# A change to a kernel

A Trainium2 kernel in raw Bass. Each change is traced through the code before it is run; then its result is given, and at the end why.

## The inputs

The reference program's inputs, by name, type and shape:

~~~text
x: float32 [16, 256, 256]
cond_1024: float32 [16, 256]
fside_BxS_0: float32 [16, 256]
mask_BxS_bk0: bool [16, 256]
L0_cond_ada_w: float32 [256, 1536]
L0_cond_ada_b: float32 [1536]
L0_cond_ssm_w1: float32 [256, 256]
L0_cond_ssm_b1: float32 [256]
L0_cond_ssm_w2: float32 [256, 256]
L0_cond_ssm_b2: float32 [256]
L0_cond_ff_w1: float32 [256, 512]
L0_cond_ff_b1: float32 [512]
L0_cond_ff_w2: float32 [512, 256]
L0_cond_ff_b2: float32 [256]
L1_cond_W_mod: float32 [256, 1536]
L1_cond_b_mod: float32 [1536]
L1_cond_W_qkv: float32 [256, 3072]
L1_cond_W_out: float32 [1024, 256]
L1_cond_b_out: float32 [256]
L1_cond_W1: float32 [256, 1024]
L1_cond_b1: float32 [1024]
L1_cond_W2: float32 [1024, 256]
L1_cond_b2: float32 [256]
L2_cond_ada_w: float32 [256, 768]
L2_cond_ada_b: float32 [768]
L2_cond_ssm_w1: float32 [256, 256]
L2_cond_ssm_b1: float32 [256]
L2_cond_ssm_w2: float32 [256, 256]
L2_cond_ssm_b2: float32 [256]
L2_cond_bwd_w1: float32 [256, 256]
L2_cond_bwd_b1: float32 [256]
L2_cond_bwd_w2: float32 [256, 256]
L2_cond_bwd_b2: float32 [256]
L2_cond_ffada_w: float32 [256, 768]
L2_cond_ffada_b: float32 [768]
L2_cond_ff_w1: float32 [256, 512]
L2_cond_ff_b1: float32 [512]
L2_cond_ff_w2: float32 [512, 256]
L2_cond_ff_b2: float32 [256]
L3_cond_Wq: float32 [256, 256]
L3_cond_bq: float32 [256]
L3_cond_Wk: float32 [256, 256]
L3_cond_bk: float32 [256]
L3_cond_Wv: float32 [256, 256]
L3_cond_bv: float32 [256]
L3_cond_W1: float32 [256, 1024]
L3_cond_b1: float32 [1024]
L3_cond_W2: float32 [1024, 256]
L3_cond_b2: float32 [256]
L3_cond_Wc: float32 [512, 1536]
L3_cond_bc: float32 [1536]
L3_cond_ln1_g: float32 [256]
L3_cond_ln1_b: float32 [256]
L3_cond_ln2_g: float32 [256]
L3_cond_ln2_b: float32 [256]
~~~

## The kernel

This version passes the check below. Parts that the changes do not touch are left out, as marked.

~~~python
from contextlib import ExitStack
import concourse.bass as bass
from concourse import mybir
ALU = mybir.AluOpType
ACT = mybir.ActivationFunctionType
F32 = mybir.dt.float32
F32R = mybir.dt.float32r
I32 = mybir.dt.int32
U8 = mybir.dt.uint8
AX_X = mybir.AxisListType.X
P = 128
BATCH, SEQ, D = 16, 256, 256
TPB = SEQ // P
DC = D // P
# ... lines 15 to 18 left out
GB = 2
GROUPS = BATCH // GB
GW = GB * SEQ
NPH = 8
L1_ATTN, L2_SSM, L3_ATTN, L3_FF = 2, 4, 6, 7
HID = {0: 256, 1: 512, 3: 1024, 4: 512, 5: 512, 7: 1024}
ACTF = {0: ACT.Gelu, 1: ACT.Gelu_apprx_tanh, 3: ACT.Gelu, 4: ACT.Gelu, 5: ACT.Gelu_apprx_tanh, 7: ACT.Gelu}
EPS = [1e-6, 1e-6, 1e-5, 1e-5, 1e-6, 1e-6, 1e-5, 1e-5]
def bass_cond_blocks(nc, t, out):
# ... lines 28 to 42 left out
    SLICES = [1] + [GROUPS if p - 1 in HID else BATCH for p in range(1, NPH)]
    SLICE_BASE = [sum(SLICES[:p]) for p in range(NPH + 1)]
# ... lines 45 to 55 left out
    VEC_SRC, BIAS_AT, LN_AT = [], {}, {}
    def vec_rows(src):
        at = sum(v.shape[0] // P for v in VEC_SRC)
# ... lines 59 to 65 left out
    NVEC = sum(v.shape[0] // P for v in VEC_SRC)
    NC = BATCH * DC
    def before(per):
        return [sum(per(q) for q in range(p)) for p in range(NPH + 1)]
    CHUNK_BASE = before(lambda q: GROUPS * HID[q] // P if q in HID else 0)
    GROUP_BASE = before(lambda q: GROUPS if q in HID else 0)
    gate_scratch = nc.dram_tensor("gate_scratch", (NPH, BATCH, 2 * D), F32).ap()
    ctx = ExitStack()
    with ctx:
        def sb(name, shape, dt=F32, scope=ctx):
            return scope.enter_context(nc.sbuf_tensor(name, shape, dt))
        def sem(name):
            return ctx.enter_context(nc.semaphore(name))
# ... lines 79 to 81 left out
        vecs = sb("vecs", [P, NVEC])
        ident = sb("ident", [P, P])
        maski = sb("maski", [P, BATCH * TPB], I32)
        spacer = sb("spacer", [P, 8])
# ... lines 86 to 90 left out
        mhalf = sb("mhalf", [P, TPB])
# ... lines 92 to 96 left out
        adaw = [sb("adaw0", [P, kcs[0], widths[0]], scope=pro)]
        condrows = sb("condrows", [3 * NC, P], scope=pro)
        mask8 = sb("mask8", [3 * NC, P], U8, scope=pro)
        vecrows = sb("vecrows", [NVEC, P], scope=pro)
# ... lines 101 to 141 left out
        wbhi, (crow, gbrow) = weight_tile("WBhi", 4096, front_b,
                                          [("crow", [BATCH, 6 * D]),
                                           ("gbrow", [BATCH, 2 * D])])
        wblo, (abrow, b2row) = weight_tile("WBlo", 4096, front_b,
                                           [("abrow", [BATCH, 6 * D]),
                                            ("b2row", [BATCH, 2 * D])])
        WA, WB = [wahi, walo], [wbhi, wblo]
        bwdrow = sb("bwdrow", [BATCH, D])
        condT = sb("condT", [P, 2, BATCH, DC])
# ... lines 151 to 153 left out
        bank = [ctx.enter_context(nc.psum_tensor(f"bank{i}", [P, 512], F32)) for i in range(8)]
        T_BANKS = [bank[7], bank[6]]
        C_BANK = bank[6]
        def w_tiles(p):
# ... lines 158 to 160 left out
            if not W2_CHUNKS[p]:
                return v1, None
# ... lines 163 to 169 stand in the diff
        phase_end = sem("phase_end")
        gate_loaded = [sem(f"gate_loaded{i}") for i in range(2 * GB)]
        ln_stats_s = sem("ln_stats"); ln_mv = sem("ln_mv"); ln_ve = sem("ln_ve"); ln_rstd = sem("ln_rstd")
        ln_xn = sem("ln_xn"); ln_tp = sem("ln_tp"); ln_nf = sem("ln_nf"); ln_lo = sem("ln_lo")
        u_mm = sem("u_mm"); h_act = sem("h_act"); h_lo = sem("h_lo")
        w2_mm = sem("w2_mm"); y_taken = sem("y_taken"); xb_ready = sem("xb_ready");
        gelu2 = sem("gelu2"); gated2 = sem("gated2")
        x_new = sem("x_new"); x_tmp = sem("x_tmp"); x_stored = sem("x_stored")
        zeros = sem("zeros")
        proj_mm = sem("proj_mm"); proj_ev = sem("proj_ev"); qk_hi = sem("qk_hi"); qk_lo = sem("qk_lo")
        v_hi = sem("v_hi"); v_lo = sem("v_lo"); s_mm = sem("s_mm"); max_ready = sem("max_ready")
        nmax_ready = sem("nmax_ready"); pool_step = sem("pool_step"); exp_ready = sem("exp_ready"); rinv_ready = sem("rinv_ready")
        prob_ready = sem("prob_ready"); prob_ready1 = sem("prob_ready1"); pt_mm = sem("pt_mm"); pt_hi = sem("pt_hi")
        pt_lo = sem("pt_lo"); pv_mm = sem("pv_mm"); o_ev = sem("o_ev"); o_hi = sem("o_hi"); o_lo = sem("o_lo")
        out_mm = sem("out_mm"); ay_taken = sem("ay_taken"); axb_ready = sem("axb_ready")
        aupd_ready = sem("aupd_ready"); ax_new = sem("ax_new"); agate_loaded = sem("agate_loaded")
        b_q = sem("b_q"); b_k = sem("b_k"); b_v = sem("b_v")
        q_hi = sem("q_hi"); q_lo = sem("q_lo"); k_hi = sem("k_hi"); k_lo = sem("k_lo")
        ENGINES = 4
# ... lines 189 to 195 stand in the diff
            pe.matmul(dst, lhs[1], rhs[0], start=start, stop=False, skip_group_check=True)
            pe.matmul(dst, lhs[0], rhs[1], start=False, stop=False, skip_group_check=True)
            return pe.matmul(dst, lhs[0], rhs[0], start=False, stop=stop, skip_group_check=True)
        def slice_views(p, s):
            n, at, views = SLICES[p], 0, []
            for w, which, k0, m0 in PARTS[p]:
                kc, m = w.shape[0] // P, w.shape[1]
                ms = m // n
                src = w.rearrange("(k p) m -> p k m", p=P)[:, :, bass.ds(s * ms, ms)]
# ... lines 205 to 210 left out
        def weights_load(sp, p, s):
            if p < NPH:
                if p > 0:
                    sp.wait_ge(w_lo, SLICE_BASE[p] + s)
                for src, st, _, _ in slice_views(p, s):
                    sp.dma_start(st, src).then_inc(w_loaded, 16)
        def weights_hi(dve, p, s):
            if p < NPH:
                views = slice_views(p, s)
                dve.wait_ge(w_loaded, LOAD_BASE[p] + 16 * len(views) * (s + 1))
                dve.memset(spacer[:, 0:1], 0.0)
                for _, st, hi, _ in views:
                    last = dve.tensor_copy(hi, st)
                last.then_inc(w_hi, 1)
        def weights_lo(pool, p, s):
            if p < NPH:
                pool.wait_ge(w_hi, SLICE_BASE[p] + s + 1)
# ... lines 228 to 243 stand in the diff
            last.then_inc(ln_mv, 1)
            dve.wait_ge(ln_mv, u + 1)
            dve.tensor_scalar(vareps[j][:, :], meanvar[j][:, :, 1], EPS[p], None, ALU.add).then_inc(ln_ve, 1)
        def ln_rsqrt(pool, p, b, j):
            pool.wait_ge(ln_ve, p * BATCH + b + 1)
            pool.tensor_tensor(rstd[j][:, :], vareps[j][:, :], mhalf[:, :], ALU.pow).then_inc(ln_rstd, 1)
# ... lines 250 to 270 stand in the diff
                                        xn[j][:, k * D + c * P:k * D + (c + 1) * P], ident[:, :])
# ... lines 272 to 281 stand in the diff
                                          scale=mod[:, p, 0, c, bass.ds(b, 1)],
                                          bias=mod[:, p, 1, c, bass.ds(b, 1)])
            last.then_inc(ln_nf, 1)
        def ln_rest(dve, p, b, j, hi, lo):
            dve.wait_ge(ln_nf, p * BATCH + b + 1)
            dve.tensor_tensor(lo, nf[j][:, :].rearrange("p (c r) -> p c r", c=DC), hi.bitcast(F32),
                              ALU.subtract).then_inc(ln_lo, 1)
        def early(n, k):
            return isinstance(n, int) and n < k
        PHASES_OF = [[p for p in range(NPH) if COND[p][0] == m] for m in range(len(ADA))]
        STEPS = []
        for m in range(len(ADA)):
            STEPS += [("rows", m, at, min(512, widths[m] - at)) for at in range(0, widths[m], 512)]
            STEPS.append(("turn", m, 0, 0))
        TURN = [STEPS.index(("turn", m, 0, 0)) for m in range(len(ADA))]
        FIRST = TURN[0] + 1
# ... lines 298 to 306 stand in the diff
                    pe.wait_ge(ada_loaded[m], 16)
                if ADA[m][2]:
                    src = [condT[:, 1, :, c] for c in range(DC)] + [condT[:, 0, :, c] for c in range(DC)]
# ... lines 310 to 316 stand in the diff
                    for s in range(2):
# ... lines 318 to 324 stand in the diff
        def cond_step_vector(dve, k):
            def then(ins):
                c_steps[0] += 1
                ins.then_inc(c_step, 1)
                dve.wait_ge(c_step, c_steps[0])
            kind, m, at, w = STEPS[k]
            dve.wait_ge(c_mm, k + 1)
            if kind == "rows":
                if at == 0:
# ... lines 334 to 340 stand in the diff
            if L2_SSM in PHASES_OF[m]:
                then(dve.tensor_tensor(b2row[:, 0:D], b2row[:, 0:D], bwdrow[:, :], ALU.add))
            for n, p in enumerate(PHASES_OF[m]):
                ga = crow[:, COND[p][3] * D:(COND[p][3] + 1) * D]
                own = b2row[:, n * D:(n + 1) * D]
                if p == L3_FF:
                    dve.tensor_copy(gbrow[:, n * D:(n + 1) * D], own)
                else:
                    dve.tensor_tensor(gbrow[:, n * D:(n + 1) * D], ga, own, ALU.mult)
                block3 = p >= L3_ATTN
                j = p - L3_ATTN
                one = gain[:, j, :, :] if block3 else mod[:, p, 0, :, :]
                sh = be[:, j, :, :] if block3 else mod[:, p, 1, :, :]
                dve.tensor_scalar(one, turned[:, n, 0, :, :], 1.0, None, ALU.add)
                last = dve.tensor_copy(sh, turned[:, n, 1, :, :])
                if block3:
                    then(last)
                    for c in range(DC):
                        g, b = (vecs[:, LN_AT[v, j] + c:LN_AT[v, j] + c + 1] for v in "gb")
                        dve.tensor_scalar(mod[:, p, 0, c, :], gain[:, j, c, :], g, None, ALU.mult)
                        last = dve.scalar_tensor_tensor(mod[:, p, 1, c, :], gain[:, j, c, :], b, be[:, j, c, :],
                                                        ALU.mult, ALU.add)
            last.then_inc(c_done, 1)
        def cond_loads(sp, m):
            if m:
                sp.wait_ge(c_done, TURN[m - 1] + 1)
            sp.dma_start(abrow[:, 0:widths[m]], t[ADA[m][1]].partition_broadcast(BATCH)).then_inc(c_loaded, 16)
            for n, p in enumerate(PHASES_OF[m]):
                sp.dma_start(b2row[:, n * D:(n + 1) * D], t[COND[p][4]].partition_broadcast(BATCH)).then_inc(c_loaded, 16)
                if p == L2_SSM:
                    sp.dma_start(bwdrow[:, :], t["L2_cond_bwd_b2"].partition_broadcast(BATCH)).then_inc(c_loaded, 16)
        def cond_store(sp, m):
            sp.wait_ge(c_done, TURN[m] + 1)
            for n, p in enumerate(PHASES_OF[m]):
                ga = COND[p][3]
                sp.dma_start(gate_scratch[p, :, 0:D], crow[:, ga * D:(ga + 1) * D]).then_inc(c_stored, 16)
                sp.dma_start(gate_scratch[p, :, D:2 * D], gbrow[:, n * D:(n + 1) * D]).then_inc(c_stored, 16)
# ... lines 378 to 383 left out
        def cond_sync(sp, g):
# ... lines 385 to 389 left out
            if g == GROUPS - 1:
                sp.wait_ge(c_stored, 16 * STORED[-1])
        U_BANKS, Y_BANKS = bank[0:2], [bank[2:4], bank[4:6]]
        LOOK = 2
        def chunks(p):
            return HID[p] // P
# ... lines 396 to 401 left out
        def ff_hidden(pe, p, g, i, c):
            w1, _ = w_tiles(p)
            n = chunk_no(p, g, c)
            if c == 0:
                pe.wait_ge(ln_lo, p * BATCH + GB * g + GB)
            if not early(n, 2):
                pe.wait_ge(h_act, n - 1)
            for k in range(DC):
                last = split3(pe, U_BANKS[c % 2][:, :], [w[:, k, c * P:(c + 1) * P] for w in w1],
                              [m[:, k, :] for m in nT[i]], k == 0, k == DC - 1)
            last.then_inc(u_mm, 1)
        def ff_activate(act, p, g, i, c):
            n, r = chunk_no(p, g, c), ring(p, i, c)
            act.wait_ge(u_mm, n + 1)
            if not early(n, HRING):
                act.wait_ge(h_lo, n + 1 - HRING)
                act.wait_ge(w2_mm, n + 1 - HRING)
            at = BIAS_AT[p] + c
            for dst in (hf[r], hh[r]):
                last = act.activation(dst[:, :], U_BANKS[c % 2][:, :], ACTF[p], bias=vecs[:, at:at + 1])
            last.then_inc(h_act, 1)
        def ff_rest(dve, p, g, i, c):
            n, r = chunk_no(p, g, c), ring(p, i, c)
            dve.wait_ge(h_act, n + 1)
            dve.tensor_tensor(hl[r][:, :], hf[r][:, :], hh[r][:, :].bitcast(F32), ALU.subtract).then_inc(h_lo, 1)
        def ff_output(pe, p, g, i, c):
# ... lines 428 to 430 left out
            if c == 0 and not early(GROUP_BASE[p] + g, 2):
                pe.wait_ge(y_taken, GB * (GROUP_BASE[p] + g - 1))
# ... lines 433 to 443 left out
        def ff_take(dve, p, g, i):
            for j in range(GB):
                dve.wait_ge(w2_mm, chunk_no(p, g + 1, 0))
                dve.wait_ge(gate_loaded[GB * i + j], gate_count(p, g, i))
                if not early(GROUP_BASE[p] + g, 1):
                    dve.wait_ge(x_new, GB * (GROUP_BASE[p] + g))
                half = 1 if p == L3_FF else 0
                dve.tensor_tensor(rows_of(upd[:, j, :]), rows_of(Y_BANKS[i][j][:, :]), gate_row(i, j, half),
                                  ALU.add if half else ALU.mult).then_inc(y_taken, 1)
        def ff_add(dve, p, g, i):
            for j in range(GB):
                n = GB * (GROUP_BASE[p] + g) + j
                b = GB * g + j
                if p == L3_FF:
                    dve.wait_ge(gated2, n - GB * GROUP_BASE[L3_FF] + 1)
                    dve.tensor_tensor(xs(b), xs(b), act2[:, j, :], ALU.add).then_inc(x_new, 1)
                    continue
                dve.wait_ge(y_taken, n + 1)
                dve.wait_ge(xb_ready, n + 1)
                if p == L2_SSM:
                    dve.memset(spacer[:, 2 + j:3 + j], 0.0)
                    dve.tensor_copy(act2[:, j, :], xs(b))
                    dve.tensor_copy(mcur[:, j, :], maski[:, bass.ds(b * TPB, TPB)])
                    dve.tensor_tensor(upd[:, j, :], upd[:, j, :], xb[:, j, :], ALU.add).then_inc(x_tmp, 1)
                    dve.wait_ge(x_tmp, 2 * b + 1)
                    dve.memset(spacer[:, 4 + j:5 + j], 0.0)
                    for k in range(TPB):
                        last = dve.copy_predicated(act2[:, j, k * D:(k + 1) * D],
                                                   mcur[:, j, k:k + 1].to_broadcast([P, D]),
                                                   upd[:, j, k * D:(k + 1) * D])
                    last.then_inc(x_tmp, 1)
                    dve.wait_ge(x_tmp, 2 * b + 2)
                    dve.memset(spacer[:, 6 + j:7 + j], 0.0)
                    dve.tensor_copy(xs(b), act2[:, j, :]).then_inc(x_new, 1)
                else:
                    dve.tensor_tensor(xs(b), upd[:, j, :], xb[:, j, :], ALU.add).then_inc(x_new, 1)
        def ff_gelu2(act, p, g):
            for j in range(GB):
                act.wait_ge(y_taken, GB * (GROUP_BASE[p] + g) + j + 1)
                act.activation(act2[:, j, :], upd[:, j, :], ACT.Gelu).then_inc(gelu2, 1)
        def ff_gate2(pool, p, g, i):
            for j in range(GB):
                pool.wait_ge(gate_loaded[GB * i + j], gate_count(p, g, i))
                pool.wait_ge(gelu2, GB * g + j + 1)
                pool.tensor_tensor(rows_of(act2[:, j, :]), rows_of(act2[:, j, :]), gate_row(i, j, 0),
# ... lines 489 to 494 stand in the diff
            if name == "tensor":
                ln_transpose(eng, p, b, j)
# ... lines 497 to 566 stand in the diff
                            eng.wait_ge(gate_loaded[GB * i + j], gate_count(p, g, i))
                            if not early(GROUP_BASE[p] + g, 1):
# ... lines 569 to 579 stand in the diff
                        if p == 0 and g == 0 and j == 0:
                            eng.wait_ge(c_stored, 16 * STORED[0])
                        eng.dma_start(gates[:, GB * i + j, :],
                                      gate_scratch[p, bass.ds(GB * g + j, 1), :].to_broadcast([P, 2 * D])
                                      ).then_inc(gate_loaded[GB * i + j], 16)
# ... lines 585 to 591 stand in the diff
            return body
        def x_store(sp, p, g):
            for j in range(GB):
                b = GB * g + j
                sp.wait_ge(x_new, GB * (GROUP_BASE[p] + g) + j + 1)
                sp.dma_start(out[bass.ds(b, 1), :, :].rearrange("b (k p) d -> p (b k) d", p=P),
                             xs(b).rearrange("p (k d) -> p k d", k=TPB)).then_inc(x_stored, 16)
# ... lines 599 to 614 stand in the diff
                if g == 0:
                    for c in range(LOOK):
                        f = {"tensor": ff_hidden, "scalar": ff_activate, "vector": ff_rest}.get(name)
                        if f:
# ... lines 619 to 625 stand in the diff
                return
            for g in range(2):
                body(eng, p, g, g, GROUPS - 1 - g)
            with eng.Fori(1, GROUPS // 2 - 1) as pair:
                for i in range(2):
                    body(eng, p, 2 * pair + i, i, 2)
            for g in range(GROUPS - 2, GROUPS):
                body(eng, p, g, g % 2, GROUPS - 1 - g)
# ... lines 634 to 642 left out
        A = L1_ATTN
        def proj_tensor(pe, b, s):
# ... lines 645 to 649 left out
            pe.wait_ge(ln_lo, A * BATCH + own + 1)
# ... lines 651 to 669 left out
        def proj_scalar(act, b, s):
# ... lines 671 to 673 left out
            if what[0] == "qk":
                if not early(n, 2):
                    act.wait_ge(qk_lo, n - 1)
                dst = qkf[what[1] % 2]
            else:
                if not early(n, 1):
                    act.wait_ge(v_lo, n)
                dst = vf
            act.activation(dst[:, :], PROJ[PROJ_SLOTS.index(s) % 2][:, :], ACT.Copy).then_inc(proj_ev, 1)
# ... lines 683 to 818 left out
        def res_vector(dve, p, b, src, done, count, n):
            dve.wait_ge(done, count)
            dve.wait_ge(agate_loaded, 16 * (n + 1))
            row = agate[:, 0:D].unsqueeze(1).to_broadcast([P, TPB, D])
# ... lines 823 to 827 left out
            dve.tensor_tensor(xs(b), aupd[:, :], axb[:, :], ALU.add).then_inc(ax_new, 1)
        def res_gpsimd(pool, b, n):
            pool.wait_ge(agate_loaded, 16 * (n + 1))
            if not early(n, 1):
                pool.wait_ge(ax_new, n)
            row = agate[:, D:2 * D].unsqueeze(1).to_broadcast([P, TPB, D])
# ... lines 834 to 836 left out
        def gate_load(sp, p, b, n):
            if not early(n, 1):
                sp.wait_ge(ax_new, n)
# ... lines 840 to 893 left out
        def mh_vector(dve, b, first, last):
            for i, ahead, now, prev, nxt in mh_slots(b, first, last):
# ... lines 896 to 904 left out
                if i == LN_SLOT and not last:
                    ln_rest(dve, A, b + 1, 0, aT[0][:, :, :], aT[1][:, :, :])
                pt_rest(dve, now[0], i % 2, 0)
                if i == 4 and not last:
                    ln_stats(dve, A, b + 1, 0)
                if i == 3 and not first:
                    res_vector(dve, A, b - 1, YB, out_mm, PAIRS * b, b - 1)
# ... lines 912 to 917 stand in the diff
            j = (i - 3) // 2
            return PAIRS * (b if j >= 0 else b - 1) + j % PAIRS, j % 2
        def mh_gpsimd(pool, b, first, last):
            for i, ahead, now, prev, nxt in mh_slots(b, first, last):
                if i % 2 and (i > 1 or not first):
                    o_rest(pool, *mh_pair(b, i))
                mh_projected("gpsimd", pool, b, i, first, last)
                if i == 5 and not last:
                    ln_rsqrt(pool, A, b + 1, 0)
                if i == 7:
                    weights_lo(pool, A + 1, b)
# ... lines 929 to 934 stand in the diff
            gate_load(sp, A, b, b)
        def mh_start(name, eng):
            if name == "tensor":
                ln_transpose(eng, A, 0, 0)
            if name == "scalar":
                ln_modulate(eng, A, 0, 0, aT_hi)
            if name == "vector":
                eng.memset(qz[0][0][:, :].bitcast(F32), 0.0)
                eng.memset(qz[0][1][:, :].bitcast(F32), 0.0)
# ... lines 944 to 954 stand in the diff
            for h in range(2):
                if name == "tensor":
# ... lines 957 to 971 left out
        S6 = L3_ATTN
# ... lines 973 to 979 left out
        def sh_qk(pe, b, j, which):
            (w, _) = w_tiles(S6)
            pe.wait_ge(ln_lo, S6 * BATCH + b + 1)
            B, lo, s = ((QB, q_lo, b_q), (KB, k_lo, b_k))[which]
# ... lines 984 to 1054 left out
        def sh_turn(name, eng, b, i, left):
            n = 1 - i
            first = isinstance(b, int) and b == 0
# ... lines 1058 to 1079 left out
            if name == "vector":
# ... lines 1081 to 1087 left out
                weights_hi(eng, S6 + 1, b)
                if left >= 1:
                    sh_qk_lo(eng, b + 1)
                pt_rest(eng, b, 0, H0)
                if left >= 1:
                    sh_v_lo(eng, b + 1, n)
                    score_max(eng, b + 1, S1[:, :], 0, SCALE1, H0)
# ... lines 1095 to 1115 stand in the diff
                    sh_ln(name, eng, b, j)
                if b == 0:
                    if name == "tensor":
# ... lines 1119 to 1144 left out
        def program(eng, name, mh_body, signs=True):
            for p in range(NPH):
                if p == L1_ATTN:
                    if name != "sync":
                        mh_start(name, eng)
                    mh_phase(eng, mh_body)
                elif p == L3_ATTN:
# ... lines 1152 to 1167 stand in the diff
            rows = t["x"].rearrange("b (k p) d -> p (b k) d", p=P)
            xv = x[:, :].rearrange("p (n d) -> p n d", d=D)
# ... lines 1170 to 1179 stand in the diff
            program(sp, "sync", mh_sync, signs=False)
# ... lines 1181 to 1187 stand in the diff
            end_phase(act, -1)
# ... lines 1189 to 1227 stand in the diff
def kernel(**inputs):
    import numpy as _np
# ... lines 1230 to 1242 left out
~~~

## The check

Each version is built for the chip and then run in the instruction-level simulator with its race detector on. The run must end, and the outputs must be finite and agree with the reference within bounds. A version can fail by a data race, a semaphore race, a deadlock, NaN or inf, wrong values, a read of memory that it has not written, or a refusal by the build. The simulator fills memory that was never written with NaN and refuses most reads of bytes that still belong to an earlier tile. The race detector takes semaphore waits and drains, with what follows from them, as order. Queue order serves between TensorE's matmuls and transposes, except in the row-tile case below; on another engine it does not order a compute instruction's write after an earlier compute instruction's read, whatever the distance. It also counts as data races, when nothing orders them, two engines on one PSUM bank and 32-partition quadrant, reads included; two matmuls from different row tiles of one tiling mode into one bank and quadrant; and two Pool instructions in which different Q7 cores both read or both write the same 16 partitions, the cores being counted from each operand's start partition. A wait on an engine's compute instruction covers its earlier compute instructions. Most reads of SBUF or PSUM bytes last written under another tensor's name are refused, padding included.

## Change 1, to the kernel above

~~~diff
--- before.py
+++ after.py
@@ -163,7 +163,7 @@
             v2 = [w[:, n1:n1 + W2_CHUNKS[p] * D].rearrange("p (k m) -> p k m", m=D) for w in W]
             return v1, v2
         pro_loads = sem("pro_loads"); x_loaded = sem("x_loaded"); mask_rows = sem("mask_rows"); cond_tp = sem("cond_tp"); cond_cols = sem("cond_cols")
-        consts = sem("consts"); ident_zero = sem("ident_zero"); silu_ready = sem("silu_ready"); x_rest = sem("x_rest")
+        consts = sem("consts"); ident_zero = sem("ident_zero"); silu_ready = sem("silu_ready"); x_rest = sem("x_rest"); x_mid = sem("x_mid"); cond_loaded = sem("cond_loaded")
         c_loaded = sem("c_loaded"); c_mm = sem("c_mm"); c_done = sem("c_done"); c_stored = sem("c_stored")
         c_step = sem("c_step"); ada_loaded = [sem(f"ada_loaded{m}") for m in range(len(ADA))]
         w_loaded = sem("w_loaded"); w_hi = sem("w_hi"); w_lo = sem("w_lo")
@@ -189,7 +189,8 @@
         def end_phase(eng, p, signs=True):
             if signs:
                 eng.drain().then_inc(phase_end, 1)
-            eng.wait_ge(phase_end, ENGINES * (p + 2))
+            ends = 1 + sum(not chained(q + 1) for q in range(p + 1))
+            eng.wait_ge(phase_end, ENGINES * ends)
         def xs(b):
             return x[:, bass.ds(b * ROWW, ROWW)]
         def split3(pe, dst, lhs, rhs, start, stop):
@@ -228,16 +229,23 @@
                 for _, st, hi, lo in slice_views(p, s):
                     last = pool.tensor_tensor(lo, st, hi.bitcast(F32), ALU.subtract)
                 last.then_inc(w_lo, 1)
-        def sets(p):
-            return 1 if p == L1_ATTN else GB
+        def sets(p, b):
+            after_one = p == L1_ATTN + 1 and early(b, 1)
+            return 1 if p == L1_ATTN or after_one else GB
         def ln_stats(dve, p, b, j):
             u = p * BATCH + b
+            if p and early(b, 2 * GB + 2):
+                if p - 1 in HID:
+                    dve.wait_ge(x_new, GB * GROUP_BASE[p - 1] + b + 1)
+                else:
+                    dve.wait_ge(ax_new, BATCH * (p == L3_FF) + b + 1)
+                dve.memset(spacer[:, 1:2], 0.0)
             for k in range(TPB):
                 last = dve.bn_stats(stats[j][:, k, :], x[:, bass.ds(b * ROWW + k * D, D)])
             last.then_inc(ln_stats_s, 1)
             dve.wait_ge(ln_stats_s, u + 1)
-            if not early(u, sets(p)):
-                dve.wait_ge(ln_xn, u + 1 - sets(p))
+            if not early(u, sets(p, b)):
+                dve.wait_ge(ln_xn, u + 1 - sets(p, b))
             dve.memset(spacer[:, 1:2], 0.0)
             for k in range(TPB):
                 last = dve.bn_aggr(meanvar[j][:, k, :], stats[j][:, k, :])
@@ -250,21 +258,35 @@
         def ln_norm(dve, p, b, j):
             u = p * BATCH + b
             dve.wait_ge(ln_rstd, u + 1)
-            if not early(u, sets(p)):
-                dve.wait_ge(ln_tp, u + 1 - sets(p))
+            if not early(u, sets(p, b)):
+                dve.wait_ge(ln_tp, u + 1 - sets(p, b))
             for k in range(TPB):
                 last = dve.tensor_scalar(xn[j][:, k * D:(k + 1) * D], x[:, bass.ds(b * ROWW + k * D, D)],
                                          meanvar[j][:, k, 0:1], rstd[j][:, k:k + 1], ALU.subtract, ALU.mult)
             last.then_inc(ln_xn, 1)
-        def t_bank(p, j):
+        def head_norms(name, eng, p):
+            for n in heads(p):
+                if name == "gpsimd":
+                    ln_rsqrt(eng, *n)
+                else:
+                    ln_stats(eng, *n)
+            if name == "vector":
+                for n in heads(p):
+                    ln_norm(eng, *n)
+        def t_bank(p, b, j):
             if p == L1_ATTN:
                 return bank[1]
-            return T_BANKS[0] if p == 0 else T_BANKS[j]
+            return T_BANKS[0] if lone_bank(p, b) else T_BANKS[j]
+        def lone_bank(p, b):
+            return p == 0 or p == 1 and early(b, 2 * GB)
         def ln_transpose(pe, p, b, j):
             u = p * BATCH + b
             pe.wait_ge(ln_xn, u + 1)
-            pe.wait_ge(ln_nf, u if p == 0 else u + 1 - sets(p))
-            T = t_bank(p, j)
+            if not early(u, 1):
+                pe.wait_ge(ln_nf, u if p == 0 or p == 1 and early(b, 2 * GB + 1) else u + 1 - sets(p, b))
+            if p == 1 and isinstance(b, int) and b == 2 * GB + 1:
+                pe.wait_ge(c_done, len(STEPS))
+            T = t_bank(p, b, j)
             for c in range(DC):
                 for k in range(TPB):
                     last = pe.transpose(T[:, c * SEQ + k * P:c * SEQ + (k + 1) * P],
@@ -272,10 +294,10 @@
             last.then_inc(ln_tp, 1)
         def ln_modulate(act, p, b, j, hi):
             u = p * BATCH + b
-            T = t_bank(p, j)
+            T = t_bank(p, b, j)
             act.wait_ge(ln_tp, u + 1)
-            if not early(u, sets(p)):
-                act.wait_ge(ln_lo, u + 1 - sets(p))
+            if not early(u, sets(p, b)):
+                act.wait_ge(ln_lo, u + 1 - sets(p, b))
             for c in range(DC):
                 for dst in (nf[j][:, c * SEQ:(c + 1) * SEQ], hi[c]):
                     last = act.activation(dst, T[:, c * SEQ:(c + 1) * SEQ], ACT.Identity,
@@ -298,9 +320,12 @@
         STORED = [sum(2 * len(PHASES_OF[q]) for q in range(m + 1)) for m in range(len(ADA))]
         C_LOADS = [sum(1 + len(PHASES_OF[q]) + (L2_SSM in PHASES_OF[q]) for q in range(m + 1))
                    for m in range(len(ADA))]
+        def c_bank(k):
+            return (C_BANK, bank[0], bank[1])[k] if k < FIRST - 1 else C_BANK
         def cond_step_tensor(pe, k):
             kind, m, at, w = STEPS[k]
-            if k:
+            B = c_bank(k)
+            if k >= FIRST - 1:
                 pe.wait_ge(c_done, k)
             if kind == "rows":
                 if at == 0:
@@ -310,7 +335,7 @@
                 else:
                     src = [siluT[:, :, c] for c in range(DC)]
                 for c in range(kcs[m]):
-                    last = pe.matmul(C_BANK[0:BATCH, 0:w], src[c], adaw[m][:, c, at:at + w],
+                    last = pe.matmul(B[0:BATCH, 0:w], src[c], adaw[m][:, c, at:at + w],
                                      start=c == 0, stop=c == kcs[m] - 1)
             else:
                 for n, p in enumerate(PHASES_OF[m]):
@@ -318,7 +343,7 @@
                         sec = COND[p][2 - s]
                         for c in range(DC):
                             o = ((n * 2 + s) * DC + c) * BATCH
-                            last = pe.transpose(C_BANK[:, o:o + BATCH], crow[:, sec * D + c * P:sec * D + (c + 1) * P],
+                            last = pe.transpose(B[:, o:o + BATCH], crow[:, sec * D + c * P:sec * D + (c + 1) * P],
                                                 ident[0:BATCH, 0:BATCH])
             last.then_inc(c_mm, 1)
         c_steps = [0]
@@ -334,7 +359,7 @@
                     dve.wait_ge(c_loaded, 16 * C_LOADS[m])
                     if m:
                         dve.wait_ge(c_stored, 16 * STORED[m - 1])
-                dve.tensor_tensor(crow[:, at:at + w], C_BANK[0:BATCH, 0:w], abrow[:, at:at + w], ALU.add
+                dve.tensor_tensor(crow[:, at:at + w], c_bank(k)[0:BATCH, 0:w], abrow[:, at:at + w], ALU.add
                                   ).then_inc(c_done, 1)
                 return
             turned = C_BANK[:, 0:128].rearrange("p (n s c b) -> p n s c b", n=2, s=2, c=DC)
@@ -489,6 +514,12 @@
                                    ALU.mult).then_inc(gated2, 1)
         def nT_unit(i, j):
             return [m[:, :, j * SEQ:(j + 1) * SEQ] for m in nT[i]]
+        def chained(p):
+            return p in HID and p - 1 in HID
+        def at(p, g):
+            return (p + 1, g - GROUPS) if isinstance(g, int) and g >= GROUPS else (p, g)
+        def heads(p):
+            return [] if p == NPH else [(p, b, b) for b in range(1 if p == L1_ATTN else GB)]
         def ln_unit(name, eng, p, g, i, j):
             b = GB * g + j
             hi, lo = nT_unit(i, j)
@@ -497,70 +528,94 @@
             if name == "scalar":
                 if not early(g, 2):
                     eng.wait_ge(u_mm, chunk_no(p, g - 1, 0))
+                elif chained(p):
+                    eng.wait_ge(u_mm, CHUNK_BASE[p] + (g - 1) * chunks(p - 1))
                 ln_modulate(eng, p, b, j, [hi[:, c, :] for c in range(DC)])
             if name == "vector":
                 ln_rest(eng, p, b, j, hi, lo)
         def ff_body(name):
             def body(eng, p, g, i, left):
                 C, ah = chunks(p), ahead_of(p)
-                in_prev = left < GROUPS - 1
+                goes_on, follows = chained(p + 1), chained(p)
+                first = isinstance(g, int) and g == 0
+                prev = (p - 1, GROUPS - 1, 1) if first and follows else None if first else (p, g - 1, 1 - i)
+                reach = left + 2 * GB if goes_on else left
                 la = (i + ah) % 2
-                units = [(g + ah, la, j) for j in range(GB)] if left >= ah else []
-                norms = [(GB * (g + ah + 1) + j, j) for j in range(GB)] if left >= ah + 1 else []
+                units = [(*at(p, g + ah), la, j) for j in range(GB)] if reach >= ah else []
+                norms = []
+                if reach >= ah + 1:
+                    pn, gn = at(p, g + ah + 1)
+                    norms = [(pn, GB * gn + j, j) for j in range(GB)]
+                elif left == 0:
+                    norms = heads(p + 1)
+                if first and p == 1:
+                    units, norms = [], []
+                if isinstance(g, int) and g == 1 and follows and name == "vector":
+                    eng.wait_ge(x_new, GB * GROUP_BASE[p])
+                slices = [0, 1] if first else [g + 1] if left > 0 else []
                 for c in range(C):
                     k = c + LOOK
-                    nxt = (g + k // C, (i + k // C) % 2, k % C) if k // C <= left else None
+                    nxt = None
+                    if k // C <= reach:
+                        pn, gn = at(p, g + k // C)
+                        nxt = (pn, gn, (i + k // C) % 2, k % C if pn == p else k - C)
+                    if nxt and nxt[0] != p and nxt[3] == 0 and name == "tensor":
+                        eng.wait_ge(w_lo, SLICE_BASE[p + 2])
                     if name == "tensor":
                         for u in units if C > GB and c == 0 else []:
-                            ln_unit(name, eng, p, *u)
+                            ln_unit(name, eng, *u)
                         if nxt:
-                            ff_hidden(eng, p, *nxt)
+                            ff_hidden(eng, *nxt)
                         for u in units[c:c + 1] if C <= GB else []:
-                            ln_unit(name, eng, p, *u)
+                            ln_unit(name, eng, *u)
                         if p == 0:
                             cond_tensor(eng, C * g + c)
                         ff_output(eng, p, g, i, c)
                     if name == "scalar":
                         if c < len(units) and C > GB:
-                            ln_unit(name, eng, p, *units[c])
+                            ln_unit(name, eng, *units[c])
                         if nxt:
-                            ff_activate(eng, p, *nxt)
+                            ff_activate(eng, *nxt)
                         if c < len(units) and C <= GB:
-                            ln_unit(name, eng, p, *units[c])
-                        if p == L3_FF and c == 1 and in_prev:
+                            ln_unit(name, eng, *units[c])
+                        if p == L3_FF and c == 1 and prev:
                             ff_gelu2(eng, p, g - 1)
                     if name == "vector":
-                        if c == 0 and in_prev:
-                            ff_take(eng, p, g - 1, 1 - i)
+                        if c == 0 and prev:
+                            ff_take(eng, *prev)
                         if c < len(units) and C > GB:
-                            ln_unit(name, eng, p, *units[c])
+                            ln_unit(name, eng, *units[c])
                         stats_at = 1 if C > GB else 0
                         if c == stats_at:
-                            for b, j in norms:
-                                ln_stats(eng, p, b, j)
+                            if p == 0 and first:
+                                eng.wait_ge(x_rest, 16)
+                                eng.memset(spacer[:, 1:2], 0.0)
+                            for n in norms:
+                                ln_stats(eng, *n)
                         if nxt:
-                            ff_rest(eng, p, *nxt)
+                            ff_rest(eng, *nxt)
                         if c < len(units) and C <= GB:
-                            ln_unit(name, eng, p, *units[c])
+                            ln_unit(name, eng, *units[c])
                         if c == stats_at + 1:
-                            for b, j in norms:
-                                ln_norm(eng, p, b, j)
-                            weights_hi(eng, p + 1, g)
-                        if c == min(C - 1, 3 if p == L3_FF else 2) and in_prev:
-                            ff_add(eng, p, g - 1, 1 - i)
+                            for n in norms:
+                                ln_norm(eng, *n)
+                            for s in slices:
+                                weights_hi(eng, p + 1, s)
+                        if c == min(C - 1, 3 if p == L3_FF else 2) and prev:
+                            ff_add(eng, *prev)
                         if p == 0:
                             cond_vector(eng, C * g + c)
                 if name == "vector":
-                    if left == 0:
+                    if left == 0 and not goes_on:
                         ff_take(eng, p, g, i)
                         ff_add(eng, p, g, i)
                 if name == "scalar" and left == 0 and p == L3_FF:
                     ff_gelu2(eng, p, g)
                 if name == "gpsimd":
-                    for b, j in norms:
-                        ln_rsqrt(eng, p, b, j)
+                    for n in norms:
+                        ln_rsqrt(eng, *n)
                     if p == L3_FF:
-                        if in_prev:
+                        if prev:
                             ff_gate2(eng, p, g - 1, 1 - i)
                     else:
                         for j in range(GB):
@@ -569,11 +624,13 @@
                                 eng.wait_ge(x_new, GB * (GROUP_BASE[p] + g))
                             eng.tensor_tensor(rows_of(xb[:, j, :]), rows_of(xs(GB * g + j)), gate_row(i, j, 1),
                                               ALU.add).then_inc(xb_ready, 1)
-                    weights_lo(eng, p + 1, g)
+                    for s in slices:
+                        weights_lo(eng, p + 1, s)
                     if left == 0 and p == L3_FF:
                         ff_gate2(eng, p, g, i)
                 if name == "sync":
-                    weights_load(eng, p + 1, g)
+                    for s in slices:
+                        weights_load(eng, p + 1, s)
                     for j in range(GB):
                         if not early(GROUP_BASE[p] + g, 2):
                             eng.wait_ge(x_new, GB * (GROUP_BASE[p] + g - 1))
@@ -585,7 +642,7 @@
                     if p == 0:
                         cond_sync(eng, g)
                     if p == L3_FF:
-                        if in_prev:
+                        if prev:
                             x_store(eng, p, g - 1)
                         if left == 0:
                             x_store(eng, p, g)
@@ -599,16 +656,18 @@
         def ff_start(name, eng, p):
             ah = ahead_of(p)
             for g in range(ah + 1):
-                for j in range(GB):
+                if g > 0:
+                    for j in range(GB):
+                        if name == "vector":
+                            if p == 0:
+                                eng.wait_ge(x_mid, 16)
+                                eng.memset(spacer[:, 1:2], 0.0)
+                            ln_stats(eng, p, GB * g + j, j)
+                        if name == "gpsimd":
+                            ln_rsqrt(eng, p, GB * g + j, j)
                     if name == "vector":
-                        if p == 0 and g > 0:
-                            eng.wait_ge(x_rest, 16)
-                        ln_stats(eng, p, GB * g + j, j)
-                    if name == "gpsimd":
-                        ln_rsqrt(eng, p, GB * g + j, j)
-                if name == "vector":
-                    for j in range(GB):
-                        ln_norm(eng, p, GB * g + j, j)
+                        for j in range(GB):
+                            ln_norm(eng, p, GB * g + j, j)
                 if g < ah:
                     for j in range(GB):
                         ln_unit(name, eng, p, g, g % 2, j)
@@ -619,7 +678,8 @@
                             f(eng, p, 0, 0, c)
         def ff_phase(name, eng, p):
             body = ff_body(name)
-            ff_start(name, eng, p)
+            if not chained(p):
+                ff_start(name, eng, p)
             if p == 0:
                 for g in range(GROUPS):
                     body(eng, p, g, g % 2, GROUPS - 1 - g)
@@ -912,6 +972,7 @@
                 if i == 7:
                     weights_hi(dve, A + 1, b)
             if last:
+                head_norms("vector", dve, A + 1)
                 o_split(dve, PAIRS * b + 7, 1)
                 res_vector(dve, A, b, YB, out_mm, PAIRS * b + PAIRS, b)
         def mh_pair(b, i):
@@ -929,6 +990,7 @@
                 if i == 9:
                     res_gpsimd(pool, b, b)
             if last:
+                head_norms("gpsimd", pool, A + 1)
                 o_rest(pool, PAIRS * b + 7, 1)
         def mh_sync(sp, b, first, last):
             weights_load(sp, A + 1, b)
@@ -944,11 +1006,7 @@
                 eng.memset(qz[1][0][:, :].bitcast(F32), 0.0)
                 eng.memset(qz[1][1][:, :].bitcast(F32), 0.0).then_inc(zeros, 1)
                 eng.wait_ge(zeros, 1)
-                ln_stats(eng, A, 0, 0)
-                ln_norm(eng, A, 0, 0)
                 ln_rest(eng, A, 0, 0, aT[0][:, :, :], aT[1][:, :, :])
-            if name == "gpsimd":
-                ln_rsqrt(eng, A, 0, 0)
             f = {"tensor": proj_tensor, "scalar": proj_scalar, "vector": proj_vector, "gpsimd": proj_gpsimd}
             for s in AHEAD:
                 f[name](eng, -1, s)
@@ -1095,21 +1153,24 @@
                 if left >= 2:
                     sh_ln(name, eng, b + 2, i)
                 if left == 0:
+                    head_norms(name, eng, S6 + 1)
                     res_vector(eng, S6, b, O1, pv_mm, H0 + b + 1, BATCH + b)
             if name == "gpsimd":
                 if left >= 3:
                     ln_rsqrt(eng, S6, b + 3, n)
                 weights_lo(eng, S6 + 1, b)
                 res_gpsimd(eng, b, BATCH + b)
+                if left == 0:
+                    head_norms(name, eng, S6 + 1)
             if name == "sync":
                 weights_load(eng, S6 + 1, b)
                 gate_load(eng, S6, b, BATCH + b)
         def sh_start(name, eng):
             for b in range(3):
                 j = b % 2
-                if name == "gpsimd":
+                if name == "gpsimd" and b == 2:
                     ln_rsqrt(eng, S6, b, j)
-                if name == "vector":
+                if name == "vector" and b == 2:
                     ln_stats(eng, S6, b, j)
                     ln_norm(eng, S6, b, j)
                 if b < 2:
@@ -1152,16 +1213,16 @@
                     sh_phase(name, eng)
                 else:
                     ff_phase(name, eng, p)
-                if p < NPH - 1:
+                if p < NPH - 1 and not chained(p + 1):
                     end_phase(eng, p, signs)
         row_srcs = [(condrows[n * NC:(n + 1) * NC, :], t[name].rearrange("b (k p) -> (b k) p", p=P))
                     for n, name in enumerate(("cond_1024", "fside_BxS_0"))]
         row_srcs.append((mask8[2 * NC:3 * NC, :], t["mask_BxS_bk0"].rearrange("b (k p) -> (b k) p", p=P)))
-        at = 0
+        row = 0
         for v in VEC_SRC:
             k = v.shape[0] // P
-            row_srcs.append((vecrows[at:at + k, :], v.rearrange("(c p) -> c p", p=P)))
-            at += k
+            row_srcs.append((vecrows[row:row + k, :], v.rearrange("(c p) -> c p", p=P)))
+            row += k
         @block.sync
         def _(sp):
             sp.dma_start(adaw[0][:, :, :], t[ADA[0][0]].rearrange("(k p) m -> p k m", p=P)).then_inc(ada_loaded[0], 16)
@@ -1170,10 +1231,12 @@
             n = GB * TPB
             sp.dma_start(xv[:, 0:n, :], rows[:, 0:n, :]).then_inc(x_loaded, 16)
             weights_load(sp, 0, 0)
-            cond_loads(sp, 0)
-            sp.dma_start(xv[:, n:, :], rows[:, n:, :]).then_inc(x_rest, 16)
+            sp.wait_ge(pro_loads, 16 * len(row_srcs[1:]))
+            sp.dma_start(xv[:, n:3 * n, :], rows[:, n:3 * n, :]).then_inc(x_mid, 16)
             for m in range(1, len(ADA)):
                 sp.dma_start(adaw[m][:, :, :], t[ADA[m][0]].rearrange("(k p) m -> p k m", p=P)).then_inc(ada_loaded[m], 16)
+                if m == 1:
+                    sp.dma_start(xv[:, 3 * n:, :], rows[:, 3 * n:, :]).then_inc(x_rest, 16)
             cond_store(sp, 0)
             cond_loads(sp, 1)
             end_phase(sp, -1, False)
@@ -1181,7 +1244,9 @@
             sp.wait_ge(x_stored, 16 * BATCH)
         @block.scalar
         def _(act):
-            for dst, src in row_srcs:
+            act.dma_start(*row_srcs[0]).then_inc(cond_loaded, 16)
+            cond_loads(act, 0)
+            for dst, src in row_srcs[1:]:
                 act.dma_start(dst, src).then_inc(pro_loads, 16)
             act.wait_ge(cond_cols, 1)
             act.activation(siluT[:, :, :], condT[:, 0, :, :], ACT.Silu).then_inc(silu_ready, 1)
@@ -1189,39 +1254,48 @@
             program(act, "scalar", mh_scalar)
         @block.tensor
         def _(pe):
-            pe.wait_ge(pro_loads, 16 * len(row_srcs))
             pe.wait_ge(consts, 1)
+            pe.wait_ge(cond_loaded, 16)
+            pe.transpose(bank[5][:, 0:NC], condrows[0:NC, :], ident[0:NC, 0:NC]).then_inc(cond_tp, 1)
+            pe.wait_ge(silu_ready, 1)
+            for k in range(FIRST - 1):
+                cond_step_tensor(pe, k)
+            pe.wait_ge(pro_loads, 16 * len(row_srcs[1:]))
             pe.wait_ge(mask_rows, 1)
-            pe.transpose(bank[5][:, 0:3 * NC], condrows[:, :], ident[0:3 * NC, 0:3 * NC])
+            pe.transpose(bank[3][:, 0:3 * NC], condrows[:, :], ident[0:3 * NC, 0:3 * NC])
             pe.transpose(bank[4][:, 0:NVEC], vecrows[:, :], ident[0:NVEC, 0:NVEC]).then_inc(cond_tp, 1)
-            pe.wait_ge(silu_ready, 1)
-            pe.wait_ge(cond_cols, 1)
-            for k in range(FIRST):
-                cond_step_tensor(pe, k)
+            cond_step_tensor(pe, FIRST - 1)
             end_phase(pe, -1)
             program(pe, "tensor", mh_tensor)
         @block.vector
         def _(dve):
-            dve.memset(mhalf[:, :], -0.5)
-            dve.wait_ge(pro_loads, 16 * len(row_srcs))
+            def columns(tile, src, n):
+                return dve.tensor_copy(tile.rearrange("p b k -> p (b k)"), src[:, n * NC:(n + 1) * NC])
+            dve.wait_ge(cond_tp, 1)
+            columns(condT[:, 0, :, :], bank[5], 0).then_inc(cond_cols, 1)
+            dve.wait_ge(x_loaded, 16)
+            dve.memset(spacer[:, 1:2], 0.0)
+            head_norms("vector", dve, 0)
+            for k in range(FIRST - 1):
+                cond_step_vector(dve, k)
+            weights_hi(dve, 0, 0)
+            dve.wait_ge(pro_loads, 16 * len(row_srcs[1:]))
             dve.tensor_copy(condrows[2 * NC:3 * NC, :], mask8[2 * NC:3 * NC, :]).then_inc(mask_rows, 1)
-            dve.wait_ge(cond_tp, 1)
-            dve.tensor_copy(condT[:, :, :, :].rearrange("p a b k -> p (a b k)"), bank[5][:, 0:2 * NC])
-            dve.tensor_copy(maski[:, :], bank[5][:, 2 * NC:3 * NC])
-            dve.tensor_copy(vecs[:, :], bank[4][:, 0:NVEC]).then_inc(cond_cols, 1)
-            dve.wait_ge(cond_cols, 1)
-            weights_hi(dve, 0, 0)
-            for k in range(FIRST):
-                cond_step_vector(dve, k)
-            dve.wait_ge(x_loaded, 16)
+            dve.wait_ge(cond_tp, 2)
+            columns(condT[:, 1, :, :], bank[3], 1)
+            dve.tensor_copy(maski[:, :], bank[3][:, 2 * NC:3 * NC])
+            dve.tensor_copy(vecs[:, :], bank[4][:, 0:NVEC])
+            cond_step_vector(dve, FIRST - 1)
             end_phase(dve, -1)
             program(dve, "vector", mh_vector)
         @block.gpsimd
         def _(pool):
+            pool.memset(mhalf[:, :], -0.5)
             pool.memset(ident[:, :], 0.0).then_inc(ident_zero, 1)
             pool.wait_ge(ident_zero, 1)
             pool.affine_select(out=ident[:, :], in_=ident[:, :], compare_op=ALU.not_equal, fill=1.0, base=0,
                                pattern=[[-1, P]], channel_multiplier=1).then_inc(consts, 1)
+            head_norms("gpsimd", pool, 0)
             weights_lo(pool, 0, 0)
             end_phase(pool, -1)
             program(pool, "gpsimd", mh_gpsimd)
~~~

### Trace

1. Hunks in order.
 - Semaphores `x_mid` and `cond_loaded` are added.
 - `end_phase` counts only unchained phase ends on `phase_end`.
 - `sets(p, b)`, the entry waits of `ln_stats`, `head_norms`, `lone_bank` and `t_bank` touch the stats/xn slots, banks 6 and 7, `x_new`, `ax_new`, `ln_nf` and `c_done`.
 - `c_bank` spreads the first cond steps over banks 6, 0 and 1.
 - `chained`, `at` and `heads` are added, and `ff_body` runs across phase borders. It takes `slices = [0, 1]` on the first group, touching `w_loaded`, `w_hi` and `w_lo`.
 - `ff_start`, `ff_phase`, the mh/sh starts and tails move the first norms earlier.
 - `at` becomes `row` in the prologue. The x load is split in three, cond loads move to the ACT queue, and the PE, DVE and Pool prologues are reordered.

2. `end_phase` counts. `chained(p)` holds for p = 1, 4 and 5, since `HID` has 0, 1, 3, 4, 5, 7. The calls are p = -1, 1, 2, 5, 6. The values of `ends` are 1, 2, 3, 4, 5: at p = 1, q = 0 adds 0 and q = 1 adds 1; at p = 5 only q = 1, 2, 5 add 1. Four engines sign each time, so the waits are 4, 8, 12, 16, 20. They match.

3. Name clash of `at`. `def at(p, g)` sits in the outer function. The prologue counter is renamed to `row`; `ff_activate` assigns its own local `at`, and the one in `STEPS` belongs to a comprehension. Nothing overwrites the function in the printed lines.

4. Prologue, first PSUM users. PE transposes `condrows[0:NC]` into bank 5 after `cond_loaded` 16 and `consts` 1. DVE waits `cond_tp` 1, copies to `condT[:, 0]` and raises `cond_cols`. ACT waits for that and raises `silu_ready`; PE waits for it. Steps k = 0, 1, 2 write banks 6, 0 and 1 with no `c_done` wait, each a different bank (1536 columns make three steps, as `crow` is 6*D wide). Step 3, the turn, waits `c_done` 3 before reusing bank 6, which DVE read at step 0. Later transposes go to banks 3 and 4, not bank 5. Does DVE collide with PE? It reads a step's bank only after `c_mm` k + 1, so no.

5. Prologue norms. `head_norms("vector", dve, 0)` follows `x_loaded` 16. DVE stalls at `ln_rstd` until Pool's `ln_rsqrt`, which waits `ln_ve` and reads `mhalf`. `mhalf` is now written by Pool first, and the later `pool.wait_ge(ident_zero, 1)` covers it. Pool reaches `head_norms` without needing DVE beyond `ln_ve`. The norms close.

6. Can the prologue queues finish? The sync engine waits `pro_loads` before loading `x_mid`; those DMAs are on ACT, before its `cond_cols` wait. `cond_store(sp, 0)` needs `c_done` 4, the turn step, which needs `c_loaded` from ACT's `cond_loads(act, 0)` and the mask chain `mask_rows` → PE → `cond_tp` 2. DVE raises `mask_rows` after `weights_hi(dve, 0, 0)`, whose load was issued earlier. No cycle appears; all engines reach phase 0.

7. Phase 0 norms and units. C = 2, so `nxt` already asks for group 1 at c = 0, whose unit must exist beforehand; `ahead_of` is in left-out lines, and two units ahead fits that. With ah = 2, `ff_start` norms groups 1 and 2 after `x_mid` (rows n to 3n), and body g = 0 norms group 3 after `x_rest`. At g = 5, 6, 7 the norms are (1,0), (1,1), (1,2), and units at g = 6, 7 are (1,0), (1,1). Phase 1's g = 0 then has empty lists. These counts fit.

8. `slices` on the first trip, p = 0, g = 0: `slices = [0, 1]`. The old code loaded one slice per body. What does slice 1 need? `weights_load` has `sp.wait_ge(w_lo, SLICE_BASE[p] + s)`. For p + 1 = 1, `SLICE_BASE[1]` = 1, so slice 0 waits `w_lo` ≥ 1 (given by the prologue's `weights_lo(pool, 0, 0)`) and slice 1 waits `w_lo` ≥ 2. That second value is raised only by `weights_lo(pool, 1, 0)` in Pool's body g = 0.

9. Where does Pool issue it? In the Pool branch the order is `ln_rsqrt` for norms, then, since p = 0 is not `L3_FF`, the loop over j containing `eng.wait_ge(gate_loaded[GB * i + j], gate_count(p, g, i))` and the `xb` add, and only then `for s in slices: weights_lo(eng, p + 1, s)`. So `w_lo` = 2 needs `gate_loaded[0]` and `gate_loaded[1]` first.

10. Who raises `gate_loaded[0]` for group 0? The sync branch does, with `.then_inc(gate_loaded[GB * i + j], 16)`. In that branch `for s in slices: weights_load(eng, p + 1, s)` comes before the gate loop. Sync issues slice 0, then stops at `w_lo` ≥ 2 for slice 1. The gate DMAs sit behind that wait on the same queue.

11. Does another line break the circle? `gate_count` is in left-out lines. It must be above zero at p = 0, g = 0: `gate_row(i, j, …)` reads `gates`, the only printed writer is this DMA, and `ff_take` uses the same count before its own read. No earlier gate load exists: `ff_start` does nothing for sync, sync's prologue has none in its printed lines, and `gate_load` raises `agate_loaded`, another semaphore. The cycle is therefore sync (waits `w_lo` 2) → Pool (waits `gate_loaded[0]` 16) → sync.

12. Was it closed before? The old sync body issued `weights_load(eng, p + 1, g)`, waiting `w_lo` ≥ SLICE_BASE + g, already raised in Pool's body g − 1 (or an earlier phase), then the gate loads. No `w_lo` wait looked into the same body. Two slices in one body create it.

13. The other engines. DVE raises `w_hi` for (1, 0) at c = 1, then waits `w_loaded` for slice 1, which never comes, so DVE stops too. PE and ACT follow. Deeper `nT` or `h` rings do not help, since the wait is on a value nobody else raises. The same shape recurs at g = 0 of phases 1, 3, 4 and 5, where Pool also waits for its gates; phase 7 has no further weights.

14. Remaining places, briefly. In phase 1's last body `heads(2)` gives (2, 0, 0): `sets` is 1, u = 32, and `ln_xn` ≥ 32 and `ln_tp` ≥ 32 are met by group 7 of phase 1. For phase 3, b = 0 uses one set (u = 48, wait 48) and b = 1 two (u = 49, wait 48), both fine. `ln_stats` waits `ax_new` b + 1, met long before the attention tail. The chained x reads wait `x_new` per image for b < 6, and from g = 1 on the bulk wait `x_new` ≥ GB * GROUP_BASE[p] covers the rest.

15. Weighing. The prologue's new accesses trace as ordered in the printed lines, and no fault was found ahead of phase 0's first body. The deadlock of steps 8 to 11 holds on every schedule, because both waits precede on their queue the instruction that the other side needs. Forecast: the run stops in phase 0, group 0, with sync at `w_lo` and Pool at `gate_loaded`.

Verdict before the run: it deadlocks (chance of passing: 4 in 100).

### Result

The version deadlocked.

~~~text
DeadlockException: Deadlock detected!
simulate(): machine quiescent with 52 timeline(s) still parked — deadlock:
  core 0 I-11917: parked on SemWait { wait: SyncWait { sync_type: semaphore, id: 121, ant_name: Some("w_loaded"), wait_mode: sem_ge_imm, wait_value: Some(96), wait_reg: None }, receive_overhead_ns: 7 }
  core 0 I-16996: parked on SemWait { wait: SyncWait { sync_type: semaphore, id: 125, ant_name: Some("gate_loaded0"), wait_mode: sem_ge_imm, wait_value: Some(16), wait_reg: None }, receive_overhead_ns: 35 }
[cut]
~~~

## Trying a fix

Steps 8 to 12 found it: sync waits `w_lo` for slice 1 before its gate loads, and Pool's parked `gate_loaded0` 16 stands before slice 0's `weights_lo`; `w_loaded` 96 is likely DVE's slice 1 in `weights_hi`. The rest of the message is cut. In chained phases Pool's `x_new` wait before `weights_lo` closes another circle, with DVE's `ff_add` behind `weights_hi`. Pool must split weights before both waits.

~~~diff
--- before.py
+++ after.py
@@ -615,4 +615,6 @@
                     for n in norms:
                         ln_rsqrt(eng, *n)
+                    for s in slices:
+                        weights_lo(eng, p + 1, s)
                     if p == L3_FF:
                         if prev:
@@ -625,6 +627,4 @@
                             eng.tensor_tensor(rows_of(xb[:, j, :]), rows_of(xs(GB * g + j)), gate_row(i, j, 1),
                                               ALU.add).then_inc(xb_ready, 1)
-                    for s in slices:
-                        weights_lo(eng, p + 1, s)
                     if left == 0 and p == L3_FF:
                         ff_gate2(eng, p, g, i)
~~~

Slice 0 now goes sync, DVE, Pool with neither a gate nor a new `x_new` in between; its `w_lo` frees slice 1, then the gate loads follow. DVE reaches `weights_hi` without this group's `xb_ready`, so delaying the `xb` add makes no new circle, and every count stays. The chained phases and the reordered prologue have not yet run to their end, and left-out lines may hide a race there, which keeps the chance below certainty. Chance of passing: 80 in 100.

The patched version passed the check.

The run confirms that the placement ends the deadlock (simulator only; not run on a chip). It cures the fault and keeps both slices in the first body, but Pool's `xb` add now queues behind the weight split, and the first gate loads behind slice 0's. The reordered prologue had in fact run to its end on the four signing engines before the patch: the printed waits on `gate_loaded` all stand behind `end_phase` with -1, which waits for four signs. "Pool must split weights before both waits" is too strong: gate loads ahead of slice 1, with DVE's slice 1 after `ff_add`, also traces free of both circles.

## Why change 1 failed

The deciding rule is the code's: a wait blocks everything behind it on its queue, so a body may not wait for a release that another engine issues behind something still to come from the waiting queue. Before the change each body handled one slice, whose `w_lo` count the previous body or phase had raised. A chip would hang too; the Trainium skill's page on debugging hangs lists unsatisfiable semaphore waits as a cause.

The trace in hindsight. The forecast was right, and steps 8 to 11 decided it. The counts recompute: `end_phase` 4, 8, 12, 16, 20; `weights_hi` at c = 1 since C = 2; u = 32 and 48. Step 11 left `gate_count` open as above zero; the message settles it at 16. Step 4's three row steps rest on an unprinted `widths[0]`, and step 7's ah = 2 on unprinted `ahead_of`. Sync's parked wait in step 15 lies in the cut part. Step 13 named the recurrences in later phases but missed the additional `x_new` circle in phases 1, 4 and 5, where `weights_hi` and `ff_add` both fall at c = 2. No run showed that circle by itself; the patched version passes through all these phases.

To carry over. When a body that handled one prefetch slice is made to handle two, check whether the second slice's load waits for a release that another engine issues later in that same body, behind something the loading queue, or a third engine held up by that slice, has still to supply.
